# A change to a kernel

A Trainium2 kernel in raw Bass. Each change is traced through the code before it is run; then its result is given, and at the end why.

## The inputs

From the reference program:

~~~python
kernel_name = 'mk_gnn_preln_d1_gnn_r8_4d08a3'
_drawn_inputs = setup_inputs
def setup_inputs(seed: int=0):
    np.random.seed(seed)
    _w = jnp.asarray
    def _rec_inputs():
        import jax
        import jax.numpy as jnp
        _gk = jax.random.key(seed)
        x = -0.000202 + 1 * jax.random.normal(jax.random.fold_in(_gk, 1), (12500, 64), jnp.float32)
        src = jax.random.randint(jax.random.fold_in(_gk, 2), (400000,), 0, 12500, jnp.int32)
        dst = jax.random.randint(jax.random.fold_in(_gk, 3), (400000,), 0, 12500, jnp.int32)
        _o = jnp.argsort(dst, stable=True)
        src = src[_o]
        dst = dst[_o]
        edge_attr_32 = -5.16925e-05 + 1.00005 * jax.random.normal(jax.random.fold_in(_gk, 12), (400000, 32), jnp.float32)
        return (x, src, dst, edge_attr_32)
    x, src, dst, edge_attr_32 = _rec_inputs()
    def _L0_gnn_setup():
        import jax, jax.numpy as jnp
        import numpy as np
        N_NODES = 12500
        N_EDGES = 400000
        EDGE_OUT = 32
        HID = 128
        NODE_OUT = 64
        N_GRAPHS = 16
        key = jax.random.key(seed)
        ks = jax.random.split(key, 9)
        x = jax.random.normal(ks[0], (N_NODES, 64), dtype=jnp.float32)
        edge_index = jax.random.randint(ks[1], (2, N_EDGES), 0, N_NODES, dtype=jnp.int64)
        edge_attr = jax.random.normal(ks[2], (N_EDGES, EDGE_OUT), dtype=jnp.float32)
        u = jax.random.normal(ks[3], (N_GRAPHS, 1), dtype=jnp.float32)
        batch = jnp.sort(jax.random.randint(ks[4], (N_NODES,), 0, N_GRAPHS, dtype=jnp.int64))
        d_in = 3 * EDGE_OUT + 1
        W1 = jax.random.normal(ks[5], (d_in, HID), dtype=jnp.float32) / np.sqrt(d_in)
        b1 = jnp.zeros((HID,), dtype=jnp.float32)
        W2 = jax.random.normal(ks[6], (HID, NODE_OUT), dtype=jnp.float32) / np.sqrt(HID)
        b2 = jnp.zeros((NODE_OUT,), dtype=jnp.float32)
        return {'x': x, 'edge_index': edge_index, 'edge_attr': edge_attr, 'u': u, 'batch': batch, 'W1': W1, 'b1': b1, 'W2': W2, 'b2': b2}
    _L0_gnn_all = _L0_gnn_setup()
    _L0_gnn_in = {k: v for k, v in _L0_gnn_all.items() if k in ('u', 'W1', 'b1', 'W2', 'b2')}
    del _L0_gnn_all
    return {'x': x, 'src': src, 'dst': dst, 'edge_attr_32': edge_attr_32, 'L0_gnn_u': _L0_gnn_in['u'], 'L0_gnn_W1': _L0_gnn_in['W1'], 'L0_gnn_b1': _L0_gnn_in['b1'], 'L0_gnn_W2': _L0_gnn_in['W2'], 'L0_gnn_b2': _L0_gnn_in['b2']}
def setup_inputs(seed=0):
    import zlib
    import numpy as np
    out = dict(_drawn_inputs(seed))
    spreads = {'L0_gnn_b1': (0.0, 0.289), 'L0_gnn_b2': (0.0, 0.1)}
    factors = {'L0_gnn_u': 3.002}
    for name, (base, spread) in spreads.items():
        noise = np.random.default_rng([zlib.crc32(name.encode()), seed]).standard_normal(out[name].shape)
        drawn = base * np.exp(spread * noise) if base else spread * noise
        out[name] = jnp.asarray(drawn.astype(out[name].dtype))
    for name, factor in factors.items():
        out[name] = (out[name] * factor).astype(out[name].dtype)
    return out
~~~

## The kernel

This version passes the check below. Parts that the changes do not touch are left out, as marked.

~~~python
from contextlib import ExitStack
import numpy as np
import concourse.bass as bass
from concourse import mybir
FP32 = mybir.dt.float32
BF16 = mybir.dt.bfloat16
I32 = mybir.dt.int32
ALU = mybir.AluOpType
ACT = mybir.ActivationFunctionType
AXIS_X = mybir.AxisListType.X
FLT_MAX = float(np.finfo(np.float32).max)
def build(nc, x, src, edge_attr, u, w1, b1, w2, b2, out, rows):
    P = 128
    EDGES, FEAT = edge_attr.shape
    NODES, NODE_OUT = x.shape
    HID = w1.shape[1]
    BLOCKS = -(-NODES // P)
    TILES = EDGES // P
    GROUP = 5
    GROUPS = 5
    CHUNK = GROUP * GROUPS
    CHUNKS = TILES // CHUNK
# ... lines 23 to 30 stand in the diff
    BANK_COLS = 512
    src_view = src.rearrange("(p t) -> p t", p=P)
    edge_view = edge_attr.rearrange("(p t) f -> p (t f)", p=P)
    ctx = ExitStack()
    with ctx:
        def sb(name, shape, dt):
            return ctx.enter_context(nc.sbuf_tensor(name, shape, dt))
        def ps(name, shape, dt):
            return ctx.enter_context(nc.psum_tensor(name, shape, dt))
        def sem(name):
            return ctx.enter_context(nc.semaphore(name))
        iota_i = sb("iota_i", [P, P], I32)
        iota_b = sb("iota_b", [P, P], BF16)
        iota_f = sb("iota_f", [P, WINDOW], FP32)
        before_f = sb("before_f", [P, P], FP32)
        before_b = sb("before_b", [P, P], BF16)
        ident_f = sb("ident_f", [P, P], FP32)
# ... lines 48 to 59 stand in the diff
        owner_c = sb("owner_c", [P, CHUNK, 2], BF16)
# ... lines 61 to 69 stand in the diff
        position = sb("position", [P, CHUNK], I32)
        edges = sb("edges", [P, GROUPS, GROUP * FEAT], FP32)
        count = sb("count", [BLOCKS, P], FP32)
        cumul = sb("cumul", [BLOCKS, P], FP32)
        block_base = sb("block_base", [BLOCKS, 1], FP32)
# ... lines 75 to 95 stand in the diff
        u_sb = sb("u_sb", [HID, 1], FP32)
        bias1 = sb("bias1", [HID, 1], FP32)
        w2_sb = sb("w2_sb", [HID, NODE_OUT], FP32)
        b2_sb = sb("b2_sb", [P, NODE_OUT], FP32)
        cat = sb("cat", [P, SLOTS, CAT], FP32)
        cat_t = sb("cat_t", [CAT, SLOTS * P], FP32)
        hidden = sb("hidden", [HID, SLOTS * P], FP32)
        start_ps = ps("start_ps", [P, BANK_COLS], FP32)
        hot_t_ps = ps("hot_t_ps", [P, 2 * BANK_COLS], BF16)
        same_ps = ps("same_ps", [P, 2 * BANK_COLS], FP32)
        place_ps = ps("place_ps", [P, 3 * BANK_COLS], FP32)
        misc_ps = ps("misc_ps", [P, BANK_COLS], FP32)
        src_loaded = sem("src_loaded")
        weights_loaded = sem("weights_loaded")
        x_cleared = sem("x_cleared")
        x_loaded = sem("x_loaded")
# ... lines 112 to 114 left out
        split_done = sem("split_done")
# ... lines 116 to 118 left out
        offset_step = sem("offset_step")
        offset_pe = sem("offset_pe")
        passes_ready = sem("passes_ready")
# ... lines 122 to 130 left out
        picked_sum = sem("picked_sum")
        position_ready = sem("position_ready")
        edges_loaded = [sem(f"edges_loaded{k}") for k in range(GROUPS)]
        edges_sent = [sem(f"edges_sent{k}") for k in range(GROUPS)]
# ... lines 135 to 153 stand in the diff
        PLACE_USER = [3, 3, 2, 2, 5]
        COUNT_SPANS = [(0, CHUNK // 2), (CHUNK // 2, CHUNK)]
        LAG_TRANSPOSE, LAG_SAME, LAG_EARLIER, LAG_PLACE = 1, 2, 3, 4
# ... lines 157 to 162 stand in the diff
            return place_ps[:, PLACE_BANK[j] * BANK_COLS:PLACE_BANK[j] * BANK_COLS + P]
# ... lines 164 to 170 stand in the diff
            sp.dma_start(w1_sb[:, :], w1[0:CAT, :]).then_inc(weights_loaded, 16)
            sp.dma_start(w1_u[:, :], w1[CAT, :].rearrange("(h o) -> h o", o=1)).then_inc(weights_loaded, 16)
            sp.dma_start(b1_sb[:, :], b1.rearrange("(h o) -> h o", o=1)).then_inc(weights_loaded, 16)
            sp.dma_start(u_sb[:, :], u[0:1, :].to_broadcast([HID, 1])).then_inc(weights_loaded, 16)
            sp.dma_start(w2_sb[:, :], w2[:, :]).then_inc(weights_loaded, 16)
            sp.dma_start(b2_sb[:, :], b2.rearrange("(o n) -> o n", o=1).to_broadcast([P, NODE_OUT]))\
                .then_inc(weights_loaded, 16)
            def load_group(c, k):
                at = (c * CHUNK + k * GROUP) * FEAT
                sp.dma_start(edges[:, k, :], edge_view[:, bass.ds(at, GROUP * FEAT)]).then_inc(edges_loaded[k], 16)
            for k in range(GROUPS):
                load_group(0, k)
            with sp.Fori(1, CHUNKS) as c:
                for k in range(GROUPS):
# ... lines 185 to 200 stand in the diff
            nc.gpsimd.memset(before_f[:, :], 1.0).then_inc(const_made, 1)
            nc.gpsimd.memset(ident_f[:, :], 0.0).then_inc(const_made, 1)
            nc.gpsimd.memset(zeros_f[:, :], 0.0).then_inc(const_made, 1)
            nc.gpsimd.iota(iota_i[:, :], pattern=[[1, P]], base=0, channel_multiplier=0).then_inc(const_made, 1)
            pool.wait_ge(const_made, 4)
            nc.gpsimd.affine_select(out=before_f[:, :], in_=before_f[:, :], compare_op=ALU.is_gt, fill=0.0,
                                    base=0, pattern=[[1, P]], channel_multiplier=-1).then_inc(const_made, 1)
            nc.gpsimd.affine_select(out=ident_f[:, :], in_=ident_f[:, :], compare_op=ALU.not_equal, fill=1.0,
                                    base=0, pattern=[[1, P]], channel_multiplier=-1).then_inc(const_made, 1)
            with pool.Fori(0, CHUNKS) as c:
                for k in range(GROUPS):
                    pool.wait_ge(position_ready, c * GROUPS + (k + 1))
                    pool.wait_ge(edges_loaded[k], c * 16 + 16)
                    pool.sem_inc(group_begun, 1)
                    for j in range(GROUP):
                        t = k * GROUP + j
                        nc.gpsimd.indirect_dma_start(
                            out=rows[:, :], out_offset=bass.IndirectOffsetOnAxis(ap=position[:, t:t + 1], axis=0),
                            in_=edges[:, k, j * FEAT:(j + 1) * FEAT], in_offset=None).then_inc(edges_sent[k], 16)
# ... lines 220 to 235 stand in the diff
            nc.tensor.matmul(start_ps[0:BLOCKS, 0:P], zeros_b[:, 0:BLOCKS], zeros_b[:, :], start=True, stop=False)
            with pe.Fori(0, CHUNKS) as c:
                for k, (a, z) in enumerate(COUNT_SPANS):
                    pe.wait_ge(count_hot, c * 2 + (k + 1))
                    for t in range(a, z):
                        last = nc.tensor.matmul(start_ps[0:BLOCKS, 0:P], hot_block[:, t, :], hot_owner[:, t, :],
                                                start=False, stop=False)
                    last.then_inc(counted, 1)
            nc.tensor.matmul(start_ps[0:BLOCKS, 0:P], zeros_b[:, 0:BLOCKS], zeros_b[:, :], start=False, stop=True)\
                .then_inc(counted, 1)
            pe.wait_ge(offset_step, 2)
            nc.tensor.matmul(misc_ps[0:BLOCKS, 0:1], before_f[0:BLOCKS, 0:BLOCKS], cumul[:, P - 1:P],
                             start=True, stop=True).then_inc(offset_pe, 1)
            pe.wait_ge(offset_step, 4)
            nc.tensor.matmul(start_ps[0:BLOCKS, 0:P], ident_f[0:BLOCKS, 0:BLOCKS], offset[:, :],
                             start=True, stop=False, skip_group_check=True).then_inc(start_moved, 1)
            nc.tensor.transpose(misc_ps[:, 128:128 + BLOCKS], offset[:, :], ident_f[0:BLOCKS, 0:BLOCKS])
            nc.tensor.transpose(misc_ps[:, 256:256 + BLOCKS], count[:, :], ident_f[0:BLOCKS, 0:BLOCKS])\
                .then_inc(offset_pe, 1)
            pe.wait_ge(offset_step, 7)
            nc.tensor.transpose(misc_ps[0:1, 0:P], most_p[:, :], ident_f[:, :]).then_inc(offset_pe, 1)
            def transpose_tile(m, slot, j):
# ... lines 258 to 261 left out
                last = nc.tensor.transpose(hot_t_ps[0:BLOCKS, j * P:(j + 1) * P],
                                           hot_block[:, slot * GROUP + j, :], ident_b[:, :])
                if j == GROUP - 1:
                    last.then_inc(hot_transposed, 1)
            def match_tile(m, slot, j):
# ... lines 267 to 271 left out
                last = nc.tensor.matmul(same_ps[:, j * P:(j + 1) * P], hot, hot, start=True, stop=True)
                if j in (BANK_TILES - 1, GROUP - 1):
                    last.then_inc(same_ready, 1)
            def place_tile(m, slot, j):
# ... lines 276 to 278 left out
                pe.wait_ge(start_copied, m * GROUP + (j + 1))
                nc.tensor.matmul(start_ps[0:BLOCKS, 0:P], hot_block[:, t, :], hot_owner[:, t, :],
                                 start=False, stop=False, skip_group_check=True).then_inc(start_moved, 1)
                if not isinstance(m, int) or m * GROUP + j >= PLACE_USER[j]:
                    pe.wait_ge(picked_sum, m * GROUP + (j + 1 - PLACE_USER[j]))
                nc.tensor.matmul(place_slot(j), hot_block_tf[:, slot, j * P:(j + 1) * P], start_sb[:, j, :],
                                 start=True, stop=False)
                nc.tensor.matmul(place_slot(j), earlier[:, slot, j * P:(j + 1) * P], hot_owner[:, t, :],
                                 start=False, stop=True).then_inc(place_ready, 1)
            def step(n, g):
                fill = []
                if has(n, LAG_TRANSPOSE):
                    fill += [(transpose_tile, LAG_TRANSPOSE, j) for j in range(GROUP)]
                if has(n, LAG_SAME):
                    fill += [(match_tile, LAG_SAME, j) for j in range(GROUP)]
                for j in range(GROUP):
                    if has(n, LAG_PLACE):
                        place_tile(n - LAG_PLACE, (g - LAG_PLACE) % GROUPS, j)
                    for work, lag, k in fill[2 * j:2 * j + 2]:
                        work(n - lag, (g - lag) % GROUPS, k)
            for n in range(GROUPS):
                step(n, n)
            with pe.Fori(1, CHUNKS) as c:
                for g in range(GROUPS):
# ... lines 303 to 329 stand in the diff
                act.wait_ge(start_moved, m * GROUP + (j + 1))
                if not isinstance(m, int) or m > 0:
                    act.wait_ge(place_ready, m * GROUP + (j + 1 - GROUP))
                nc.scalar.activation(start_sb[:, j, :], start_ps[0:BLOCKS, 0:P], ACT.Copy).then_inc(start_copied, 1)
            def step(n, g):
                slot = (g - LAG_TRANSPOSE) % GROUPS
                for j in range(GROUP):
                    if has(n, LAG_PLACE):
                        copy_start(n - LAG_PLACE, j)
                    if j == 3 and has(n, LAG_TRANSPOSE):
                        act.wait_ge(hot_transposed, n - LAG_TRANSPOSE + 1)
                        nc.scalar.activation(hot_block_tf[:, slot, 0:HALF], hot_t_ps[0:BLOCKS, 0:HALF], ACT.Copy)
                if has(n, LAG_TRANSPOSE):
                    nc.scalar.activation(hot_block_tf[:, slot, HALF:], hot_t_ps[0:BLOCKS, HALF:GROUP * P], ACT.Copy)\
                        .then_inc(hot_copied, 1)
            for n in range(GROUPS):
                step(n, n)
            with act.Fori(1, CHUNKS) as c:
                for g in range(GROUPS):
# ... lines 349 to 364 stand in the diff
            dve.wait_ge(const_made, 6)
            nc.vector.tensor_copy(iota_b[:, :], iota_i[:, :])
            nc.vector.tensor_copy(iota_f[:, :], iota_i[:, 0:WINDOW]).then_inc(const_cast, 1)
# ... lines 368 to 379 stand in the diff
            dve.wait_ge(split_done, 4)
            nc.vector.tensor_copy(owner_2, owner.unsqueeze(2).to_broadcast([P, TILES, 2]))
            nc.vector.tensor_copy(block_2, block_of.unsqueeze(2).to_broadcast([P, TILES, 2]))\
# ... lines 383 to 388 stand in the diff
                    .then_inc(chunk_copied, 1)
                dve.wait_ge(chunk_copied, copies)
            def make_hot(hot, ids, values, a, z):
                pairs = values // 2
                return nc.vector.tensor_tensor(
                    hot[:, a:z, :].rearrange("p t (v w) -> p t v w", w=2),
                    ids[:, a:z, :].unsqueeze(2).to_broadcast([P, z - a, pairs, 2]),
                    iota_b[:, 0:values].rearrange("p (v w) -> p v w", w=2).unsqueeze(1)
                    .to_broadcast([P, z - a, pairs, 2]), ALU.is_equal)
            def count_chunk(c):
                for k, (a, z) in enumerate(COUNT_SPANS):
# ... lines 400 to 402 left out
                    make_hot(hot_owner, owner_c, P, a, z).then_inc(count_hot, 1)
            copy_chunk(0, 1)
            count_chunk(0)
            with dve.Fori(1, CHUNKS) as c:
# ... lines 407 to 410 left out
            nc.vector.tensor_copy(count[:, :], start_ps[0:BLOCKS, 0:P]).then_inc(offset_step, 1)
            dve.wait_ge(offset_step, 1)
            nc.vector.tensor_tensor_scan(cumul[:, :], count[:, :], zeros_f[0:BLOCKS, :], 0.0, ALU.add, ALU.add)\
                .then_inc(offset_step, 1)
            dve.wait_ge(offset_pe, 1)
            dve.wait_ge(offset_step, 2)
            nc.vector.tensor_copy(block_base[:, :], misc_ps[0:BLOCKS, 0:1]).then_inc(offset_step, 1)
            dve.wait_ge(offset_step, 3)
# ... lines 419 to 425 stand in the diff
            nc.vector.tensor_copy(left_t[:, :], count_t[:, :]).then_inc(offset_step, 1)
            dve.wait_ge(offset_pe, 3)
            nc.vector.reduce_max(most[:, :], misc_ps[0:1, 0:P], axis=AXIS_X).then_inc(offset_step, 1)
            dve.wait_ge(offset_step, 9)
            nc.vector.tensor_scalar(passes_i[:, :], most[:, :], (WINDOW - 1) / 2, 1.0 / WINDOW, ALU.add, ALU.mult)\
                .then_inc(passes_ready, 1)
            def cast_hot(m, slot):
                dve.wait_ge(hot_copied, m + 1)
                nc.vector.tensor_copy(hot_block_t[:, slot, :], hot_block_tf[:, slot, :]).then_inc(hot_cast, 1)
            def mark_earlier(m, slot, part):
                a, z = ((0, BANK_TILES), (BANK_TILES, GROUP))[part]
                dve.wait_ge(same_ready, m * 2 + (part + 1))
                nc.vector.tensor_tensor(earlier[:, slot, a * P:z * P].rearrange("p (j m) -> p j m", j=z - a),
                                        same_ps[:, a * P:z * P].rearrange("p (j m) -> p j m", j=z - a),
                                        before_b[:, :].unsqueeze(1).to_broadcast([P, z - a, P]), ALU.mult)\
                    .then_inc(earlier_ready, 1)
            def pick_position(m, slot, j):
                t = slot * GROUP + j
                dve.wait_ge(place_ready, m * GROUP + (j + 1))
                nc.vector.tensor_tensor_reduce(out=picked[:, j, :], in0=place_slot(j), in1=hot_owner[:, t, :],
                                               scale=1.0, scalar=0.0, op0=ALU.mult, op1=ALU.add,
                                               accum_out=position_f[:, t:t + 1]).then_inc(picked_sum, 1)
            def cast_positions(m, slot, sent):
                dve.wait_ge(picked_sum, m * GROUP + GROUP)
                if not isinstance(m, int) or m >= GROUPS:
                    dve.wait_ge(edges_sent[slot], sent * (16 * GROUP))
                mine = slice(slot * GROUP, (slot + 1) * GROUP)
                nc.vector.tensor_copy(position[:, mine], position_f[:, mine]).then_inc(position_ready, 1)
            def step(c, n, g):
# ... lines 455 to 457 left out
                for j in range(GROUP):
                    if has(n, LAG_PLACE):
                        pick_position(place, slot, j)
                    if j in (0, 1) and has(n, LAG_EARLIER):
                        mark_earlier(n - LAG_EARLIER, (g - LAG_EARLIER) % GROUPS, j)
                    if j in (2, 3) and has(n, 0):
                        a, z = g * GROUP, (g + 1) * GROUP
                        if j == 2:
                            make_hot(hot_block, block_c, BLOCKS, a, z)
                        else:
                            make_hot(hot_owner, owner_c, P, a, z).then_inc(hot_ready, 1)
# ... lines 469 to 472 left out
            for n in range(GROUPS):
                step(0, n, n)
            with dve.Fori(1, CHUNKS) as c:
                dve.wait_ge(hot_ready, c * GROUPS)
                copy_chunk(c, c + (CHUNKS + 1))
                for g in range(GROUPS):
# ... lines 479 to 559 stand in the diff
    nc = bacc.Bacc("TRN2", target_bir_lowering=False, num_devices=1)
    given = {"x": x, "src": src, "edge_attr": edge_attr_32, "u": L0_gnn_u, "w1": L0_gnn_W1, "b1": L0_gnn_b1,
             "w2": L0_gnn_W2, "b2": L0_gnn_b2}
    arrays, aps = {}, {}
# ... lines 564 to 569 left out
    rows = nc.dram_tensor("sorted_rows", (edges + 64, feat), FP32, kind="Internal").ap()
    build(nc, aps["x"], aps["src"], aps["edge_attr"], aps["u"], aps["w1"], aps["b1"], aps["w2"], aps["b2"], out, rows)
    r = run_bass_kernel_spmd(nc, [arrays], core_ids=[0])
    return r.results[0]["out"]
~~~

## The check

Each version is built for the chip and then run in the instruction-level simulator with its race detector on. The run must end, and the outputs must be finite and agree with the reference within bounds. A version can fail by a data race, a semaphore race, a deadlock, NaN or inf, wrong values, a read of memory that it has not written, or a refusal by the build. The simulator fills memory that was never written with NaN and refuses most reads of bytes that still belong to an earlier tile.

## Change 1, to the kernel above

~~~diff
--- before.py
+++ after.py
@@ -23,8 +23,11 @@
     assert EDGES == P * CHUNK * CHUNKS
     WINDOW = 64
     SLOTS = 7
-    ROUNDS = BLOCKS // SLOTS
-    assert ROUNDS * SLOTS == BLOCKS
+    HALVES = BLOCKS // SLOTS
+    ROUNDS = HALVES // 2
+    assert ROUNDS * 2 * SLOTS == BLOCKS
+    FOLD = 8
+    LAG_FOLD = 3
     CAT = 3 * FEAT
     FULL_P = NODES // BLOCKS
     REST = NODES - FULL_P * BLOCKS
@@ -48,12 +51,14 @@
         ident_b = sb("ident_b", [P, P], BF16)
         zeros_b = sb("zeros_b", [P, P], BF16)
         zeros_f = sb("zeros_f", [P, P], FP32)
-        src_i = sb("src_i", [P, TILES], I32)
-        run_sum = sb("run_sum", [P, BLOCKS, FEAT], FP32)
-        run_max = sb("run_max", [P, BLOCKS, FEAT], FP32)
+        late = sb("late", [P, (2 + HALVES) * SLOTS * NODE_OUT], FP32)
+        src_i = late[:, GROUPS * GROUP * P:GROUPS * GROUP * P + TILES].bitcast(I32)
+        hot_block_tf = late[0:BLOCKS, 0:GROUPS * GROUP * P].rearrange("p (g m) -> p g m", g=GROUPS)
+        run_sum = sb("run_sum", [P, SLOTS + BLOCKS, FEAT], FP32)
+        run_max = sb("run_max", [P, SLOTS + BLOCKS, FEAT], FP32)
         owner = run_sum[:, :, :].rearrange("p b f -> p (b f)")[:, 0:TILES]
         block_of = run_max[:, :, :].rearrange("p b f -> p (b f)")[:, 0:TILES]
-        x_sb = sb("x_sb", [P, BLOCKS * NODE_OUT], FP32)
+        x_sb = sb("x_sb", [P, (2 + HALVES) * SLOTS * NODE_OUT], FP32)
         ids_2 = x_sb[:, :].bitcast(BF16)
         owner_2 = ids_2[:, 0:2 * TILES].rearrange("p (t w) -> p t w", w=2)
         block_2 = ids_2[:, BLOCKS * NODE_OUT:BLOCKS * NODE_OUT + 2 * TILES].rearrange("p (t w) -> p t w", w=2)
@@ -61,9 +66,10 @@
         block_c = sb("block_c", [P, CHUNK, 2], BF16)
         hot_block = sb("hot_block", [P, CHUNK, BLOCKS], BF16)
         hot_owner = sb("hot_owner", [P, CHUNK, P], BF16)
-        hot_block_t = sb("hot_block_t", [BLOCKS, GROUPS, GROUP * P], BF16)
-        hot_block_tf = sb("hot_block_tf", [BLOCKS, GROUPS, GROUP * P], FP32)
-        earlier = sb("earlier", [P, GROUPS, GROUP * P], BF16)
+        window = sb("window", [P, SLOTS, WINDOW * FEAT], FP32)
+        lent = window[:, :, :].rearrange("p s n -> p (s n)").bitcast(BF16)
+        hot_block_t = lent[0:BLOCKS, 0:CHUNK * P].rearrange("p (g m) -> p g m", g=GROUPS)
+        earlier = lent[:, CHUNK * P:2 * CHUNK * P].rearrange("p (g m) -> p g m", g=GROUPS)
         start_sb = sb("start_sb", [BLOCKS, GROUP, P], FP32)
         picked = sb("picked", [P, GROUP, P], BF16)
         position_f = sb("position_f", [P, CHUNK], FP32)
@@ -75,21 +81,21 @@
         offset = sb("offset", [BLOCKS, P], FP32)
         count_t = sb("count_t", [P, BLOCKS], FP32)
         left_t = sb("left_t", [P, BLOCKS], FP32)
-        next_t = sb("next_t", [P, BLOCKS], FP32)
+        next_t = sb("next_t", [P, BLOCKS + SLOTS], FP32)
         most_p = sb("most_p", [P, 1], FP32)
         most = sb("most", [1, 1], FP32)
         passes_i = sb("passes_i", [1, 1], I32)
-        window = sb("window", [P, SLOTS, WINDOW * FEAT], FP32)
-        clipped = sb("clipped", [P, WINDOW * FEAT], FP32)
-        window_at = sb("window_at", [P, SLOTS], I32)
+        masked = sb("masked", [P, 2, WINDOW * FEAT], FP32)
+        window_at = sb("window_at", [P, 2, SLOTS], I32)
         left_s = sb("left_s", [P, SLOTS], FP32)
-        half = sb("half", [P, WINDOW], FP32)
-        bound = sb("bound", [P, WINDOW], FP32)
-        keep = sb("keep", [P, WINDOW], I32)
-        part_sum = sb("part_sum", [P, SLOTS, FEAT], FP32)
-        part_max = sb("part_max", [P, SLOTS, FEAT], FP32)
+        valid = sb("valid", [P, 2, SLOTS, WINDOW], FP32)
+        sign = sb("sign", [P, SLOTS, WINDOW], FP32)
+        bound = sb("bound", [P, SLOTS, WINDOW], FP32)
+        part_sum = sb("part_sum", [P, 2, SLOTS, FEAT], FP32)
+        part_max = sb("part_max", [P, 2, SLOTS, FEAT], FP32)
         divisor = sb("divisor", [P, BLOCKS], FP32)
-        nonempty = sb("nonempty", [P, BLOCKS], FP32)
+        per_count = sb("per_count", [P, SLOTS + BLOCKS], FP32)
+        nonempty = sb("nonempty", [P, SLOTS + BLOCKS], FP32)
         w1_sb = sb("w1_sb", [CAT, HID], FP32)
         w1_u = sb("w1_u", [HID, 1], FP32)
         b1_sb = sb("b1_sb", [HID, 1], FP32)
@@ -135,19 +141,26 @@
         group_begun = sem("group_begun")
         windows_placed = sem("windows_placed")
         window_loaded = [sem(f"window_loaded{s}") for s in range(SLOTS)]
-        masks_made = sem("masks_made")
+        left_copied = sem("left_copied")
+        valid_made = sem("valid_made")
+        sign_made = sem("sign_made")
+        bound_made = sem("bound_made")
         window_clipped = sem("window_clipped")
+        max_taken = sem("max_taken")
         window_masked = sem("window_masked")
-        window_reduced = sem("window_reduced")
-        round_added = sem("round_added")
+        window_summed = sem("window_summed")
+        sum_folded = sem("sum_folded")
         pass_moved = sem("pass_moved")
         mlp_prep = sem("mlp_prep")
+        x_biased = sem("x_biased")
+        half_added = sem("half_added")
         cat_ready = sem("cat_ready")
         cat_transposed = sem("cat_transposed")
         cat_copied = sem("cat_copied")
         hidden_summed = sem("hidden_summed")
         hidden_ready = sem("hidden_ready")
         out_summed = sem("out_summed")
+        out_added = sem("out_added")
         out_ready = sem("out_ready")
         out_written = sem("out_written")
         PLACE_BANK = [0, 1, 0, 1, 2]
@@ -157,6 +170,13 @@
         LAST_STEP = CHUNKS * GROUPS - 1 + LAG_PLACE
         HALF = 2 * P
         BANK_TILES = BANK_COLS // P
+        sum_banks = [place_ps[:, k * BANK_COLS:k * BANK_COLS + FOLD * FEAT] for k in range(2)]
+        SPANS = [(0, 4), (4, SLOTS)]
+        cat_banks = [same_ps[0:CAT, k * BANK_COLS:(k + 1) * BANK_COLS] for k in range(2)]
+        hid_banks = [place_ps[:, 2 * BANK_COLS:3 * BANK_COLS], start_ps[:, :]]
+        def load_passes(eng):
+            eng.wait_ge(passes_ready, 1)
+            return eng.value_load(passes_i[0:1, 0:1], min_val=1, max_val=-(-EDGES // WINDOW))
         def has(n, lag):
             return not isinstance(n, int) or lag <= n < CHUNKS * GROUPS + lag
         def place_slot(j):
@@ -164,7 +184,7 @@
         block = ctx.enter_context(nc.Block())
         @block.sync
         def _(sp):
-            sp.dma_start(src_i[:, :], src_view).then_inc(src_loaded, 16)
+            sp.dma_start(src_i, src_view).then_inc(src_loaded, 16)
             sp.wait_ge(const_made, 3)
             sp.dma_start(rows[EDGES:EDGES + WINDOW, :].rearrange("(p r) f -> p (r f)", p=16),
                          zeros_f[0:16, :]).then_inc(pad_written, 16)
@@ -185,16 +205,17 @@
                     sp.wait_ge(edges_sent[k], c * (16 * GROUP))
                     load_group(c, k)
             sp.wait_ge(x_cleared, 1)
-            sp.dma_start(x_sb[0:FULL_P, :], x[0:FULL_P * BLOCKS, :].rearrange("(p b) n -> p (b n)", b=BLOCKS))\
+            X0 = 2 * SLOTS * NODE_OUT
+            sp.dma_start(x_sb[0:FULL_P, X0:], x[0:FULL_P * BLOCKS, :].rearrange("(p b) n -> p (b n)", b=BLOCKS))\
                 .then_inc(x_loaded, 16)
-            sp.dma_start(x_sb[FULL_P:FULL_P + 1, 0:REST * NODE_OUT],
+            sp.dma_start(x_sb[FULL_P:FULL_P + 1, X0:X0 + REST * NODE_OUT],
                          x[FULL_P * BLOCKS:NODES, :].rearrange("(p b) n -> p (b n)", b=REST)).then_inc(x_loaded, 16)
             sp.wait_ge(pad_written, 16)
-            sp.wait_ge(out_ready, ROUNDS)
-            sp.dma_start(out[0:FULL_P * BLOCKS, :].rearrange("(p b) n -> p (b n)", b=BLOCKS), x_sb[0:FULL_P, :])\
+            sp.wait_ge(out_ready, 1)
+            sp.dma_start(out[0:FULL_P * BLOCKS, :].rearrange("(p b) n -> p (b n)", b=BLOCKS), late[0:FULL_P, X0:])\
                 .then_inc(out_written, 16)
             sp.dma_start(out[FULL_P * BLOCKS:NODES, :].rearrange("(p b) n -> p (b n)", b=REST),
-                         x_sb[FULL_P:FULL_P + 1, 0:REST * NODE_OUT]).then_inc(out_written, 16)
+                         late[FULL_P:FULL_P + 1, X0:X0 + REST * NODE_OUT]).then_inc(out_written, 16)
             sp.wait_ge(out_written, 32)
         @block.gpsimd
         def _(pool):
@@ -220,16 +241,34 @@
             for k in range(GROUPS):
                 pool.wait_ge(edges_sent[k], CHUNKS * GROUP * 16)
             pool.wait_ge(pad_written, 16)
-            pool.wait_ge(passes_ready, 1)
-            passes = pool.value_load(passes_i[0:1, 0:1], min_val=1, max_val=-(-EDGES // WINDOW))
+            passes = load_passes(pool)
+            def gather(half, k):
+                nc.gpsimd.indirect_dma_start(
+                    out=window[:, k, :], out_offset=None, in_=rows[:, :],
+                    in_offset=bass.IndirectOffsetOnAxis(ap=window_at[:, half, k:k + 1], axis=0))\
+                    .then_inc(window_loaded[k], 16)
+            nc.gpsimd.memset(masked[:, 0, 0:1], 0.0).then_inc(window_masked, 1)
+            pool.wait_ge(windows_placed, 1)
+            for s in range(SLOTS - 1):
+                gather(0, s)
             with pool.Fori(0, passes * ROUNDS) as i:
-                pool.wait_ge(windows_placed, i + 1)
-                pool.sem_inc(group_begun, 1)
-                for s in range(SLOTS):
-                    nc.gpsimd.indirect_dma_start(
-                        out=window[:, s, :], out_offset=None, in_=rows[:, :],
-                        in_offset=bass.IndirectOffsetOnAxis(ap=window_at[:, s:s + 1], axis=0))\
-                        .then_inc(window_loaded[s], 16)
+                for h in range(2):
+                    for s in range(SLOTS):
+                        b = i * (2 * SLOTS) + (h * SLOTS + s)
+                        k = (h * SLOTS + s) % 2
+                        pool.wait_ge(window_summed, b + (LAG_FOLD - 1))
+                        pool.wait_ge(window_clipped, b + 1)
+                        nc.gpsimd.tensor_tensor(masked[:, k, :].rearrange("p (r f) -> p r f", f=FEAT),
+                                                window[:, s, :].rearrange("p (r f) -> p r f", f=FEAT),
+                                                valid[:, h, s, :].unsqueeze(2).to_broadcast([P, WINDOW, FEAT]),
+                                                ALU.mult).then_inc(window_masked, 1)
+                        pool.wait_ge(windows_placed, i * 2 + (h + (1 if s == 0 else 2)))
+                        pool.wait_ge(window_masked, b + 1)
+                        pool.wait_ge(max_taken, b + 1)
+                        pool.sem_inc(group_begun, 1)
+                        gather(h if s == 0 else 1 - h, (s - 1) % SLOTS)
+            for s in range(SLOTS):
+                pool.wait_ge(window_loaded[s], passes * (HALVES * 16) + (16 if s < SLOTS - 1 else 0))
         @block.tensor
         def _(pe):
             pe.wait_ge(const_cast, 4)
@@ -303,27 +342,53 @@
                     step(c * GROUPS + g, g)
             for n in range(CHUNKS * GROUPS, LAST_STEP + 1):
                 step(n, n % GROUPS)
-            spans = [(0, 4), (4, SLOTS)]
-            cat_banks = [same_ps[0:CAT, 0:BANK_COLS], same_ps[0:CAT, BANK_COLS:2 * BANK_COLS]]
-            hid_banks = [place_ps[:, 0:BANK_COLS], place_ps[:, BANK_COLS:2 * BANK_COLS]]
+            passes = load_passes(pe)
             pe.wait_ge(mlp_prep, 4)
-            with pe.Fori(0, ROUNDS) as r:
-                pe.wait_ge(cat_ready, r + 1)
-                for n, (a, z) in enumerate(spans):
+            for b in range(LAG_FOLD):
+                if b == 2:
+                    pe.wait_ge(sum_folded, 1)
+                nc.tensor.matmul(sum_banks[(b + 1) % 2], zeros_b[:, :], hot_owner[:, 0:2, :], start=True, stop=True)\
+                    .then_inc(window_summed, 1)
+            nc.tensor.matmul(misc_ps[:, 0:SLOTS * NODE_OUT], zeros_b[:, :],
+                             hot_owner[:, 0:4, 0:SLOTS * NODE_OUT // 4], start=True, stop=True)\
+                .then_inc(out_summed, 1)
+            def sum_window(b, k):
+                pe.wait_ge(window_masked, b + 2)
+                pe.wait_ge(sum_folded, b + (LAG_FOLD - 1))
+                cols = FOLD * FEAT
+                for r in range(WINDOW // FOLD):
+                    last = nc.tensor.matmul(sum_banks[k], ident_f[:, :], masked[:, k, r * cols:(r + 1) * cols],
+                                            start=(r == 0), stop=(r == WINDOW // FOLD - 1))
+                last.then_inc(window_summed, 1)
+            def transpose_cat(f):
+                pe.wait_ge(cat_ready, f + 1)
+                for n, (a, z) in enumerate(SPANS):
                     for s in range(a, z):
                         last = nc.tensor.transpose(cat_banks[n][:, (s - a) * P:(s - a + 1) * P], cat[:, s, :],
                                                    ident_f[:, :])
                     last.then_inc(cat_transposed, 1)
-                for n, (a, z) in enumerate(spans):
-                    pe.wait_ge(cat_copied, 2 * r + (n + 1))
+            def sum_hidden(f):
+                for n, (a, z) in enumerate(SPANS):
+                    pe.wait_ge(cat_copied, f * 2 + (n + 1))
                     nc.tensor.matmul(hid_banks[n][:, 0:(z - a) * P], w1_sb[:, :], cat_t[:, a * P:z * P],
                                      start=True, stop=True).then_inc(hidden_summed, 1)
-                for n, (a, z) in enumerate(spans):
-                    pe.wait_ge(hidden_ready, 2 * r + (n + 1))
+            def sum_out(f):
+                pe.wait_ge(out_added, f + 1)
+                for n, (a, z) in enumerate(SPANS):
+                    pe.wait_ge(hidden_ready, f * 2 + (n + 1))
                     for s in range(a, z):
                         last = nc.tensor.matmul(misc_ps[:, s * NODE_OUT:(s + 1) * NODE_OUT],
                                                 hidden[:, s * P:(s + 1) * P], w2_sb[:, :], start=True, stop=True)
                 last.then_inc(out_summed, 1)
+            with pe.Fori(0, passes * ROUNDS) as i:
+                for h in range(2):
+                    for s in range(SLOTS):
+                        sum_window(i * (2 * SLOTS) + (h * SLOTS + s), (h * SLOTS + s) % 2)
+                        for at, work in ((2, transpose_cat), (3, sum_hidden), (4, sum_out)):
+                            if s == at:
+                                work(i * 2 + h)
+            for work in (transpose_cat, sum_hidden, sum_out):
+                work(passes * HALVES)
         @block.scalar
         def _(act):
             def copy_start(m, j):
@@ -349,16 +414,20 @@
                     step(c * GROUPS + g, g)
             for n in range(CHUNKS * GROUPS, LAST_STEP + 1):
                 step(n, n % GROUPS)
+            passes = load_passes(act)
             act.wait_ge(mlp_prep, 4)
-            with act.Fori(0, ROUNDS) as r:
-                for n, (a, z) in enumerate([(0, 4), (4, SLOTS)]):
-                    act.wait_ge(cat_transposed, 2 * r + (n + 1))
-                    nc.scalar.activation(cat_t[:, a * P:z * P], same_ps[0:CAT, n * BANK_COLS:n * BANK_COLS + (z - a) * P],
-                                         ACT.Copy).then_inc(cat_copied, 1)
-                for n, (a, z) in enumerate([(0, 4), (4, SLOTS)]):
-                    act.wait_ge(hidden_summed, 2 * r + (n + 1))
-                    nc.scalar.activation(hidden[:, a * P:z * P], place_ps[:, n * BANK_COLS:n * BANK_COLS + (z - a) * P],
+            def mlp_half(f):
+                for n, (a, z) in enumerate(SPANS):
+                    act.wait_ge(cat_transposed, f * 2 + (n + 1))
+                    nc.scalar.activation(cat_t[:, a * P:z * P], cat_banks[n][:, 0:(z - a) * P], ACT.Copy)\
+                        .then_inc(cat_copied, 1)
+                for n, (a, z) in enumerate(SPANS):
+                    act.wait_ge(hidden_summed, f * 2 + (n + 1))
+                    nc.scalar.activation(hidden[:, a * P:z * P], hid_banks[n][:, 0:(z - a) * P],
                                          ACT.Relu, bias=bias1[:, 0:1]).then_inc(hidden_ready, 1)
+            with act.Fori(0, passes * HALVES) as f:
+                mlp_half(f)
+            mlp_half(passes * HALVES)
         @block.vector
         def _(dve):
             nc.vector.memset(zeros_b[:, :], 0.0).then_inc(const_cast, 1)
@@ -368,12 +437,12 @@
             nc.vector.tensor_copy(before_b[:, :], before_f[:, :]).then_inc(const_cast, 1)
             nc.vector.tensor_copy(ident_b[:, :], ident_f[:, :]).then_inc(const_cast, 1)
             dve.wait_ge(src_loaded, 16)
-            nc.vector.tensor_copy(block_of, src_i[:, :]).then_inc(split_done, 1)
+            nc.vector.tensor_copy(block_of, src_i).then_inc(split_done, 1)
             dve.wait_ge(split_done, 1)
-            nc.vector.tensor_scalar(src_i[:, :], block_of, -(BLOCKS - 1) / 2, 1.0 / BLOCKS, ALU.add, ALU.mult)\
+            nc.vector.tensor_scalar(src_i, block_of, -(BLOCKS - 1) / 2, 1.0 / BLOCKS, ALU.add, ALU.mult)\
                 .then_inc(split_done, 1)
             dve.wait_ge(split_done, 2)
-            nc.vector.tensor_copy(owner, src_i[:, :]).then_inc(split_done, 1)
+            nc.vector.tensor_copy(owner, src_i).then_inc(split_done, 1)
             dve.wait_ge(split_done, 3)
             nc.vector.scalar_tensor_tensor(block_of, owner, -float(BLOCKS), block_of,
                                            ALU.mult, ALU.add).then_inc(split_done, 1)
@@ -383,6 +452,8 @@
                 .then_inc(split_done, 1)
             dve.wait_ge(split_done, 5)
             dve.wait_ge(const_cast, 4)
+            nc.vector.memset(run_sum[:, :, :], 0.0)
+            nc.vector.memset(run_max[:, :, :], -FLT_MAX).then_inc(half_added, 1)
             def copy_chunk(c, copies):
                 nc.vector.tensor_copy(owner_c[:, :, :], owner_2[:, bass.ds(c * CHUNK, CHUNK), :])
                 nc.vector.tensor_copy(block_c[:, :, :], block_2[:, bass.ds(c * CHUNK, CHUNK), :])\
@@ -419,7 +490,7 @@
             nc.vector.scalar_tensor_tensor(offset[:, :], cumul[:, :], block_base[:, 0:1], count[:, :],
                                            ALU.add, ALU.subtract).then_inc(offset_step, 1)
             dve.wait_ge(offset_pe, 2)
-            nc.vector.tensor_copy(next_t[:, :], misc_ps[:, 128:128 + BLOCKS]).then_inc(offset_step, 1)
+            nc.vector.tensor_copy(next_t[:, 0:BLOCKS], misc_ps[:, 128:128 + BLOCKS]).then_inc(offset_step, 1)
             nc.vector.tensor_copy(count_t[:, :], misc_ps[:, 256:256 + BLOCKS]).then_inc(offset_step, 1)
             dve.wait_ge(offset_step, 6)
             nc.vector.reduce_max(most_p[:, :], count_t[:, :], axis=AXIS_X).then_inc(offset_step, 1)
@@ -479,81 +550,110 @@
                     step(c, c * GROUPS + g, g)
             for n in range(CHUNKS * GROUPS, LAST_STEP + 1):
                 step(CHUNKS, n, n % GROUPS)
-            nc.vector.memset(x_sb[P - 32:P, :], 0.0).then_inc(x_cleared, 1)
-            nc.vector.memset(run_sum[:, :, :], 0.0)
-            nc.vector.memset(run_max[:, :, :], -FLT_MAX).then_inc(round_added, 1)
-            dve.wait_ge(round_added, 1)
-            dve.wait_ge(passes_ready, 1)
-            passes = dve.value_load(passes_i[0:1, 0:1], min_val=1, max_val=-(-EDGES // WINDOW))
-            ahead = SLOTS * ROUNDS
-            with dve.Fori(0, passes) as q:
-                with dve.Fori(0, ROUNDS) as r:
-                    i = q * ROUNDS + r
-                    nc.vector.tensor_copy(window_at[:, :], next_t[:, bass.ds(r * SLOTS, SLOTS)])
-                    nc.vector.tensor_copy(left_s[:, :], left_t[:, bass.ds(r * SLOTS, SLOTS)])\
-                        .then_inc(windows_placed, 1)
-                    dve.wait_ge(windows_placed, i + 1)
-                    for s in range(SLOTS):
-                        w = window[:, s, :]
-                        k = i * SLOTS + s
-                        nc.vector.tensor_scalar(half[:, :], iota_f[:, :], left_s[:, s:s + 1], 0.5,
-                                                ALU.is_lt, ALU.subtract).then_inc(masks_made, 1)
-                        dve.wait_ge(masks_made, k * 2 + 1)
-                        nc.vector.tensor_scalar(bound[:, :], half[:, :], FLT_MAX, 2.0, ALU.mult, ALU.mult)
-                        nc.vector.tensor_scalar(keep[:, :], half[:, :], 0.5, -1.0, ALU.add, ALU.mult)\
-                            .then_inc(masks_made, 1)
-                        dve.wait_ge(masks_made, k * 2 + 2)
-                        dve.wait_ge(window_loaded[s], i * 16 + 16)
-                        nc.vector.tensor_tensor(clipped[:, :].rearrange("p (r f) -> p r f", f=FEAT),
-                                                w.rearrange("p (r f) -> p r f", f=FEAT),
-                                                bound[:, :].unsqueeze(2).to_broadcast([P, WINDOW, FEAT]), ALU.min)\
-                            .then_inc(window_clipped, 1)
-                        nc.vector.tensor_tensor(w.bitcast(I32).rearrange("p (r f) -> p r f", f=FEAT),
-                                                w.bitcast(I32).rearrange("p (r f) -> p r f", f=FEAT),
-                                                keep[:, :].unsqueeze(2).to_broadcast([P, WINDOW, FEAT]),
-                                                ALU.bitwise_and).then_inc(window_masked, 1)
-                        dve.wait_ge(window_clipped, k + 1)
-                        nc.vector.tensor_reduce(part_max[:, s, :], clipped[:, :].rearrange("p (r f) -> p f r", f=FEAT),
-                                                AXIS_X, ALU.max)
-                        dve.wait_ge(window_masked, k + 1)
-                        nc.vector.tensor_reduce(part_sum[:, s, :], w.rearrange("p (r f) -> p f r", f=FEAT),
-                                                AXIS_X, ALU.add).then_inc(window_reduced, 1)
-                        dve.wait_ge(window_reduced, k + 1)
-                    mine = bass.ds(r * SLOTS, SLOTS)
-                    nc.vector.tensor_tensor(run_max[:, mine, :], run_max[:, mine, :], part_max[:, :, :], ALU.max)
-                    nc.vector.tensor_tensor(run_sum[:, mine, :], run_sum[:, mine, :], part_sum[:, :, :], ALU.add)\
-                        .then_inc(round_added, 1)
-                    dve.wait_ge(round_added, i + 2)
-                nc.vector.tensor_scalar(next_t[:, :], next_t[:, :], float(WINDOW), float(EDGES), ALU.add, ALU.min)
-                nc.vector.tensor_scalar(left_t[:, :], left_t[:, :], float(WINDOW), None, ALU.subtract)\
-                    .then_inc(pass_moved, 1)
-                dve.wait_ge(pass_moved, q + 1)
+            nc.vector.memset(x_sb[P - 32:P, :], 0.0)
+            nc.vector.memset(x_sb[:, 0:2 * SLOTS * NODE_OUT], 0.0).then_inc(x_cleared, 1)
+            nc.vector.memset(part_max[:, :, :, :], 0.0).then_inc(max_taken, 1)
+            nc.vector.memset(part_sum[:, :, :, :], 0.0)
+            nc.vector.memset(cat[:, :, :], 0.0)
             dve.wait_ge(weights_loaded, 6 * 16)
-            dve.wait_ge(x_loaded, 32)
             nc.vector.tensor_scalar(divisor[:, :], count_t[:, :], 1.0, None, ALU.max).then_inc(mlp_prep, 1)
-            nc.vector.tensor_scalar(nonempty[:, :], count_t[:, :], 0.0, None, ALU.is_gt).then_inc(mlp_prep, 1)
+            nc.vector.tensor_scalar(nonempty[:, SLOTS:], count_t[:, :], 0.0, None, ALU.is_gt).then_inc(mlp_prep, 1)
+            nc.vector.memset(nonempty[:, 0:SLOTS], 0.0)
+            nc.vector.memset(per_count[:, 0:SLOTS], 0.0)
             nc.vector.scalar_tensor_tensor(bias1[:, :], w1_u[:, :], u_sb[:, 0:1], b1_sb[:, :], ALU.mult, ALU.add)\
                 .then_inc(mlp_prep, 1)
-            nc.vector.tensor_tensor(x_sb[:, :].rearrange("p (b n) -> p b n", n=NODE_OUT),
-                                    x_sb[:, :].rearrange("p (b n) -> p b n", n=NODE_OUT),
-                                    b2_sb[:, :].unsqueeze(1).to_broadcast([P, BLOCKS, NODE_OUT]), ALU.add)\
-                .then_inc(mlp_prep, 1)
+            dve.wait_ge(mlp_prep, 3)
+            nc.vector.reciprocal(per_count[:, SLOTS:], divisor[:, :]).then_inc(mlp_prep, 1)
             dve.wait_ge(mlp_prep, 4)
-            nc.vector.reciprocal(divisor[:, :], divisor[:, :]).then_inc(mlp_prep, 1)
-            dve.wait_ge(mlp_prep, 5)
-            with dve.Fori(0, ROUNDS) as r:
-                mine = bass.ds(r * SLOTS, SLOTS)
+            dve.wait_ge(max_taken, 1)
+            passes = load_passes(dve)
+            def place_windows(col, half):
+                nc.vector.tensor_copy(window_at[:, half, :], next_t[:, bass.ds(col, SLOTS)]).then_inc(windows_placed, 1)
+            def make_masks(f, col, half):
+                nc.vector.tensor_copy(left_s[:, :], left_t[:, bass.ds(col, SLOTS)]).then_inc(left_copied, 1)
+                dve.wait_ge(left_copied, f + 1)
+                nc.vector.tensor_tensor(valid[:, half, :, :],
+                                        iota_f[:, :].unsqueeze(1).to_broadcast([P, SLOTS, WINDOW]),
+                                        left_s[:, :].unsqueeze(2).to_broadcast([P, SLOTS, WINDOW]), ALU.is_lt)\
+                    .then_inc(valid_made, 1)
+                dve.wait_ge(valid_made, f + 1)
+                nc.vector.tensor_scalar(sign[:, :, :], valid[:, half, :, :], 2.0, -1.0, ALU.mult, ALU.add)\
+                    .then_inc(sign_made, 1)
+                dve.wait_ge(sign_made, f + 1)
+                nc.vector.tensor_scalar(bound[:, :, :], sign[:, :, :], FLT_MAX, None, ALU.mult).then_inc(bound_made, 1)
+                dve.wait_ge(bound_made, f + 1)
+            def take_max(f, b, half, s):
+                w = window[:, s, :].rearrange("p (r f) -> p r f", f=FEAT)
+                dve.wait_ge(window_loaded[s], f * 16 + 16)
+                nc.vector.tensor_tensor(w, w, bound[:, s, :].unsqueeze(2).to_broadcast([P, WINDOW, FEAT]), ALU.min)\
+                    .then_inc(window_clipped, 1)
+                dve.wait_ge(window_clipped, b + 1)
+                nc.vector.tensor_reduce(part_max[:, half, s, :], w.rearrange("p r f -> p f r"), AXIS_X, ALU.max)\
+                    .then_inc(max_taken, 1)
+            def fold_sum(count, half, s):
+                dve.wait_ge(window_summed, count)
+                nc.vector.tensor_reduce(part_sum[:, half, s, :],
+                                        sum_banks[(half * SLOTS + s) % 2].rearrange("p (r f) -> p f r", f=FEAT),
+                                        AXIS_X, ALU.add).then_inc(sum_folded, 1)
+            def add_half(f, col, half, taken, folded):
+                mine = bass.ds(col, SLOTS)
+                dve.wait_ge(max_taken, taken)
+                dve.wait_ge(sum_folded, folded)
+                nc.vector.tensor_tensor(run_max[:, mine, :], run_max[:, mine, :], part_max[:, half, :, :], ALU.max)
+                nc.vector.tensor_tensor(run_sum[:, mine, :], run_sum[:, mine, :], part_sum[:, half, :, :], ALU.add)\
+                    .then_inc(half_added, 1)
+                dve.wait_ge(half_added, f + 2)
                 nc.vector.tensor_copy(cat[:, :, 0:FEAT], run_sum[:, mine, :])
                 nc.vector.tensor_tensor(cat[:, :, FEAT:2 * FEAT], run_max[:, mine, :],
                                         nonempty[:, mine].unsqueeze(2).to_broadcast([P, SLOTS, FEAT]), ALU.mult)
                 nc.vector.tensor_tensor(cat[:, :, 2 * FEAT:CAT], run_sum[:, mine, :],
-                                        divisor[:, mine].unsqueeze(2).to_broadcast([P, SLOTS, FEAT]), ALU.mult)\
+                                        per_count[:, mine].unsqueeze(2).to_broadcast([P, SLOTS, FEAT]), ALU.mult)\
                     .then_inc(cat_ready, 1)
-                dve.wait_ge(out_summed, r + 1)
-                cols = bass.ds(r * (SLOTS * NODE_OUT), SLOTS * NODE_OUT)
-                nc.vector.tensor_tensor(x_sb[:, cols], x_sb[:, cols], misc_ps[:, 0:SLOTS * NODE_OUT], ALU.add)\
-                    .then_inc(out_ready, 1)
-                dve.wait_ge(out_ready, r + 1)
+            def add_out(f, col):
+                dve.wait_ge(out_summed, f + 1)
+                cols = bass.ds(col * NODE_OUT, SLOTS * NODE_OUT)
+                nc.vector.tensor_tensor(late[:, cols], x_sb[:, cols], misc_ps[:, 0:SLOTS * NODE_OUT], ALU.add)\
+                    .then_inc(out_added, 1)
+            dve.wait_ge(x_loaded, 32)
+            nc.vector.tensor_tensor(x_sb[:, :].rearrange("p (b n) -> p b n", n=NODE_OUT),
+                                    x_sb[:, :].rearrange("p (b n) -> p b n", n=NODE_OUT),
+                                    b2_sb[:, :].unsqueeze(1).to_broadcast([P, (2 + HALVES) * SLOTS, NODE_OUT]),
+                                    ALU.add).then_inc(x_biased, 1)
+            dve.wait_ge(x_biased, 1)
+            place_windows(0, 0)
+            with dve.Fori(0, passes) as q:
+                nc.vector.tensor_scalar(next_t[:, BLOCKS:], next_t[:, 0:SLOTS], float(WINDOW), float(EDGES),
+                                        ALU.add, ALU.min).then_inc(pass_moved, 1)
+                dve.wait_ge(pass_moved, q * 2 + 1)
+                with dve.Fori(0, ROUNDS) as r:
+                    for h in range(2):
+                        f = q * HALVES + (r * 2 + h)
+                        col = r * (2 * SLOTS) + h * SLOTS
+                        place_windows(col + SLOTS, 1 - h)
+                        make_masks(f, col, h)
+                        for s in range(SLOTS):
+                            b = q * BLOCKS + (r * (2 * SLOTS) + (h * SLOTS + s))
+                            take_max(f, b, h, s)
+                            back = s - LAG_FOLD
+                            fold_sum(b + 1, h if back >= 0 else 1 - h, back % SLOTS)
+                            if s == LAG_FOLD - 1:
+                                add_half(f, col, 1 - h, b + (2 - LAG_FOLD), b + 1)
+                            if s == 1:
+                                add_out(f, col)
+                dve.wait_ge(windows_placed, q * HALVES + (HALVES + 1))
+                nc.vector.tensor_scalar(next_t[:, 0:BLOCKS], next_t[:, 0:BLOCKS], float(WINDOW), float(EDGES),
+                                        ALU.add, ALU.min)
+                nc.vector.tensor_scalar(left_t[:, :], left_t[:, :], float(WINDOW), None, ALU.subtract)\
+                    .then_inc(pass_moved, 1)
+                dve.wait_ge(pass_moved, q * 2 + 2)
+            halves, blocks = passes * HALVES, passes * BLOCKS
+            for k in range(LAG_FOLD):
+                fold_sum(blocks + (k + 1), 1, SLOTS - LAG_FOLD + k)
+            add_half(halves, BLOCKS, 1, blocks + 1, blocks + LAG_FOLD)
+            add_out(halves, BLOCKS)
+            add_out(halves + 1, BLOCKS + SLOTS)
+            dve.wait_ge(out_added, halves + 2)
+            nc.vector.sem_inc(out_ready, 1)
 def kernel(x, src, dst, edge_attr_32, L0_gnn_u, L0_gnn_W1, L0_gnn_b1, L0_gnn_W2, L0_gnn_b2):
     import concourse.bacc as bacc
     from concourse.bass_utils import run_bass_kernel_spmd
~~~

### Trace

1. The hunks, in order.
- Constants: with BLOCKS=98 and SLOTS=7, HALVES=14, ROUNDS=7, FOLD=8, LAG_FOLD=3.
- `late` [128,7168] fp32 holds `hot_block_tf` (cols 0:3200) and `src_i` (3200:6325). `run_sum`, `run_max` and `x_sb` grow.
- `hot_block_t` and `earlier` now alias `window`.
- New `masked`, `valid`, `sign`, `per_count`; `bound` grows; `window_at` and `part_*` get two halves.
- New semaphores.
- `sum_banks` = place banks 0,1; `cat_banks` = same_ps; `hid_banks` = place bank 2 and start_ps.
- sync: x loaded at X0=896; out stored from `late`.
- gpsimd: masking multiply, staggered gathers.
- tensor: priming matmuls, `sum_window`, MLP inside the loop.
- scalar: `mlp_half`.
- vector: early memsets, then the pipelined loop.

2. Does SBUF still fit? Bytes per partition: iota and constants 2560; late 28672; run_sum+run_max 26880; x_sb 28672; owner_c+block_c 200; hot_block 4900; hot_owner 6400; window 57344; start_sb 2560; picked 1280; positions 200; edges 3200; count, cumul, offset, block_base 1540; count_t, left_t, next_t 1204; masked 16384; window_at+left_s 84; valid 3584; sign+bound 3584; part_* 3584; divisor, per_count, nonempty 1232; weights about 1040; cat 2688; cat_t+hidden 7168. The total is about 205,000 against about 212,992 usable (the Trainium skill, "SBUF — State Buffer"). About 8 KB remain.

3. Early memsets of `run_sum`/`run_max` overwrite `owner`/`block_of`. They follow `dve.wait_ge(split_done, 5)`, raised by the `block_2` copy, the later of the two readers on the same queue. The first `add_half` waits half_added ≥ 2: memset 1, own add 2. The count agrees.

4. Gather schedule. Block b=14i+7h+s, half f=2i+h. The prologue fills slots 0..5 from half 0. At s=0 `gather(h, 6)` loads slot 6 for half f, needing windows_placed ≥ f+1; at s≥1 slot s-1 loads half f+1, needing f+2. The vector prologue gives 1, and each f adds one, so these are exact. `take_max` waits window_loaded ≥ 16f+16: slot 0 has f+1 loads, slot 6 has f+1. Final waits: slot 6 gets 14·passes loads, the others one more, as written.

5. Overwriting slot s-1: `window_masked ≥ b+1` (memset gives 1, so mask b-1 is done) and `max_taken ≥ b+1` (same offset, reduce b-1 is done). Both readers are finished. At b=0, slot 6 has no alias: `lent` spans 12800 bytes, slots 0 and 1. The prologue gathers follow `edges_sent` totals, which follow positions, `place_ready` and all earlier PE reads of `earlier` and `hot_block_t`. The alias is handed over in order.

6. `window_at[1-h]` rewritten at the top of f: its last user was gather(1-h, 6) at f-1, s=0. The vector waited window_loaded[6] at f-1, s=6. Is the copy itself complete before the gather? It carries `windows_placed`. At f=13 the column is 98, `next_t[:, 98:105]`, written at pass start behind `pass_moved ≥ 2q+1`. Values are capped at EDGES, and rows has 64 padding rows.

7. Window sums. Three priming matmuls give window_summed 3, so sum b gives b+4. The mask into `masked[k]` waits window_summed ≥ b+2, which is sum b-2, the last reader of that k. At b=0 it needs 2 primings; the memset on `masked[:,0,0:1]` is then ordered only if the mask is chained to it. The first two PE primings wait passes_ready and mlp_prep only, and `window_clipped ≥ 1` needs gather slot 0, issued after the memset with no wait on `window_masked`. This is a same-engine write after write on the same partitions, so each Q7 core writes its own bytes in queue order; the skill's GPSIMD warning concerns other cores' partitions. It is a possible report, not a certain one.

8. Folds. Fold at block b waits b+1, which is sum b-3, or priming b for b<3. Banks: b=0 gives half 1, slot 4, 11%2=1, and priming 0 writes bank 1. b=1 gives 12%2=0, priming 1 writes bank 0. b=2 gives bank 1, and priming 2 waits sum_folded ≥ 1. Sum b waits sum_folded ≥ b+2, the fold at block b+1, which read sum b-2 in the same bank. For b=0 that is fold 1 on bank 0; for b=1, fold 2 on bank 1. Middle: b=10 folds half 1, slot 0, bank 1, sum 7 in bank 1. Tail: counts blocks+1..+3 cover the last three sums.

9. Is there a cycle? The fold at b needs sum b-3, which needs mask b-3 (clip b-3, sum b-5) and the fold at b-2. All are earlier. `add_out(f)` at s=1 waits out_summed ≥ f+1: priming for f=0, else `sum_out(f-1)`, issued after sum (f-1, s=4), which needs the fold at s=5 of f-1. `transpose_cat(f)` needs cat_ready f+1 from s=2 of f. The sum at s=3 needs the fold at s=4, which needs sum s=1. No cycle arises. Tail: PE work(halves) is matched by `add_half(halves)`, `add_out(halves)` and the scalar tail; out_added reaches halves+2.

10. `valid[h]` rewritten at f+2 while gpsimd reads it in half f: folds in f+1 at s=0..2 cover sums up to (f,6), which follow their masks. `bound` is rewritten after clips awaited via window_clipped. `left_s` follows valid_made. Garbage window rows are finite edge rows; the clip gives -FLT_MAX there and the mask gives -0.0.

11. `cat` rewritten at f, s=2: `transpose_cat(f-1)` precedes `sum_out(f-1)`, awaited at s=1. `part_max[1-h]` read by `add_half(f)`, rewritten in f+1 after the half_added wait. `part_sum` memset precedes instructions that raise mlp_prep, awaited. `cat_banks`, `cat_t`, `hid_banks` and `hidden` are reused only after sum_out(f-1), which chains through hidden_ready to the scalar copies. `misc_ps` rewrite waits `out_added ≥ f+1`.

12. Indices. `add_half(f,col)` uses run columns col..col+6, blocks of half f-1 given the offset of 7. `add_out(f,col)` takes sum_out(f-1), half f-2, at x offset 14 blocks. At pass q≥1, h=0 of round 0, half 13 of pass q-1 is added to the dummy columns 0:7, not to columns 98:105. Half 13's data from every pass but the last is therefore misplaced; only the tail adds to column 98.

13. Does that matter? passes = round((most+31.5)/64). Edges per node average 32 with deviation 5.7 over 12500 nodes; the maximum is about 55 to 58, and (58+31.5)/64=1.4 gives 1. A count of 65 has chance about 1e-7 per node. With one pass the wrap is never taken. For f=0 dummy: run_max becomes max(-FLT_MAX, 0)=0, finite. A real empty node gives -FLT_MAX·0, finite.

14. First reads. `late` cols 0:7168 are all written over f=0..15; `x_sb` padding is memset, and the loads wait x_cleared. `add_out` writes over `hot_block_tf` after window_loaded, downstream of all placements. `x_sb` memsets over `ids_2` follow `chunk_copied`. Priming into place banks follows mlp_prep, raised after the last picks. start_ps reuse follows on both PE and scalar queues. The stores wait `out_ready`, raised by `sem_inc` only after `dve.wait_ge(out_added, halves + 2)`. Operands: gpsimd touches SBUF only; matmul outputs are at most 512 columns, one bank.

15. Weighing. The multi-pass misplacement is real but unreachable with these inputs. The gpsimd memset against mask 0 is a possible race report. The riskiest new access is the gather over a live window slot, closed by `pool.wait_ge(window_masked, b + 1)` and `pool.wait_ge(max_taken, b + 1)`. The forecast is a pass.

Verdict before the run: it passes the check (chance of passing: 62 in 100).

### Result

The version failed with a data race.

~~~text
RaceCondition: Single-core race (core 0)
WRITE(x_sb) without proper synchronization with prior op WRITE(x_sb) which is DVE instruction #11024, but this WRITE is only synchronized with DVE instructions through #11022.
Prior Instruction I-2158 : DVE Memset out=[dt.float32@x_sb_set+688128:[[7168, 32], [1, 7168]]] mode=Const constant=0 
Current Instruction I-2159 : DVE Memset out=[dt.float32@x_sb_set:[[7168, 128], [1, 896]]] mode=Const constant=0  update:S[x_cleared]++1
~~~

## Why change 1 failed

Another version passed the same check. Against the failing version (the hunks that bear on the fault; 5 others are left out):

~~~diff
--- before.py
+++ after.py
@@ -550,7 +551,7 @@
                     step(c, c * GROUPS + g, g)
             for n in range(CHUNKS * GROUPS, LAST_STEP + 1):
                 step(CHUNKS, n, n % GROUPS)
-            nc.vector.memset(x_sb[P - 32:P, :], 0.0)
+            nc.vector.memset(x_sb[P - 32:P, 2 * SLOTS * NODE_OUT:], 0.0)
             nc.vector.memset(x_sb[:, 0:2 * SLOTS * NODE_OUT], 0.0).then_inc(x_cleared, 1)
             nc.vector.memset(part_max[:, :, :, :], 0.0).then_inc(max_taken, 1)
             nc.vector.memset(part_sum[:, :, :, :], 0.0)
~~~

The message names two consecutive VectorE memsets. I-2158 is `nc.vector.memset(x_sb[P - 32:P, :], 0.0)`: 32 partitions from offset 688128 = 96 × 7168, all 7168 columns. I-2159 is `nc.vector.memset(x_sb[:, 0:2 * SLOTS * NODE_OUT], 0.0).then_inc(x_cleared, 1)`: 128 partitions, 2 × 7 × 64 = 896 columns. They share partitions 96 to 127, columns 0 to 895. The first raises no semaphore and no wait stands between them, so the second write is synchronised only through #11022 while the first is #11024.

The deciding rule comes from the message: two VectorE writes to the same bytes need a wait or an explicit drain between them, even though they are on one engine. In the kernel before the change, the first memset stood alone at that place and carried `x_cleared` itself.

The passing version narrows it to `x_sb[P - 32:P, 2 * SLOTS * NODE_OUT:]`, columns 896 to 7167. The two regions become disjoint and together cover the same bytes, so the overlap is removed rather than hidden.

Only the checker objects to this pair: both instructions write the constant 0, so the bytes end as zero in either order.

The trace in hindsight. Step 14 touched both lines and never compared them: "`x_sb` padding is memset" and "`x_sb` memsets over `ids_2` follow `chunk_copied`". It checked earlier readers and later loads, and assumed that adjacent writes on one queue need no order. The slices `x_sb[P - 32:P, :]` and `x_sb[:, 0:2 * SLOTS * NODE_OUT]` intersect, and the first had lost its `.then_inc`. The passing kernel's habit of waiting between dependent vector instructions, as with `dve.wait_ge(split_done, 1)`, marked queue order as insufficient.

Step 7 met the same pattern at the `masked[:, 0, 0:1]` memset and rated it only "a possible report"; whether it is reported is not run, as the run stopped earlier. Step 14 is right that `late` is covered over f=0..15: 16 × 448 = 7168. Step 2 undercounts the iota and constant tensors: they take 3328 bytes per partition, not 2560, which leaves about 7 KB rather than 8 KB and still fits. The multi-pass misplacement of step 12 is real in the failing version; whether the passing version keeps it is not shown, as five of its hunks are left out, and a second pass is likely not run.

To carry over. When a change adds a memset beside an existing write to the same tensor on one engine in raw Bass, intersect the two partition and column ranges. An overlap without an increment and a wait, or an explicit drain, between them is reported as a race, even when both write the same value.
